# A change to a kernel

A Trainium2 kernel in raw Bass. Each change is traced through the code before it is run; then its result is given, and at the end why.

## The inputs

From the reference program:

~~~python
kernel_name = 'mk_gnn_preln_d2_gnn_r32_1899d2'
~~~

The reference program's inputs, by name, type and shape:

~~~text
x: float32 [3125, 64]
src: int32 [103125]
dst: int32 [103125]
edge_weight: float32 [103125]
L0_gnn_W0: float32 [64, 64]
L0_gnn_b0: float32 [64]
L0_gnn_W1: float32 [64, 64]
L0_gnn_b1: float32 [64]
L1_gnn_W1: float32 [128, 128]
L1_gnn_b1: float32 [128]
L1_gnn_W2: float32 [128, 64]
L1_gnn_b2: float32 [64]
~~~

## The kernel

This version passes the check below. Parts that the changes do not touch are left out, as marked.

~~~python
import concourse.bass as bass
from concourse import mybir
from contextlib import ExitStack
N = 3125
F = 64
HID = 128
E = 103125
PN = 125
NB = N // PN
TE = 128
GT = 16
GE = GT * TE
NG = -(-E // GE)
PAIRS = (NG - 1) // 2
AHEAD = 2
TILES = (NG + AHEAD) * GT
LAST = -(-(E - (NG - 1) * GE) // TE)
# ... lines 18 to 32 stand in the diff
    f32, bf16, i32 = mybir.dt.float32, mybir.dt.bfloat16, mybir.dt.int32
# ... lines 34 to 37 left out
    with ctx:
        def sb(name, shape, dt=f32):
            return ctx.enter_context(nc.sbuf_tensor(name, shape, dt))
        def sem(name):
            return ctx.enter_context(nc.semaphore(name))
# ... lines 43 to 60 stand in the diff
        w0_sb = sb("w0_sb", [F, F])
# ... lines 62 to 72 left out
        before = sb("before", [128, 128], bf16)
# ... lines 74 to 83 stand in the diff
        tabi = sb("tabi", [1, NG + AHEAD], i32)
        flag = sb("flag", [128, 6])
# ... lines 86 to 91 left out
        idx = [sb(f"idx{k}", [128, GT], i32) for k in range(2)]
# ... lines 93 to 98 stand in the diff
        def carve(words, dt=f32, parts=128):
            at[0] += words
            assert at[0] <= ARENA, at[0]
            view = arena[0:parts, at[0] - words:at[0]]
            return view if dt == f32 else view.bitcast(dt)
        BK = [carve(GT * NB // 2, bf16).rearrange("p (t b) -> p t b", b=NB) for _ in range(2)]
        BP = carve(GT * NB).rearrange("p (t b) -> p t b", b=NB)
        S1 = [carve(GT * NS // 2, bf16).rearrange("p (s t) -> p s t", t=GT) for _ in range(2)]
# ... lines 107 to 109 left out
        OD = carve(NB * W // 2, bf16).rearrange("p (w b) -> p w b", b=NB)
        WD = [[carve(NB * W // 2, bf16).rearrange("p (w b) -> p w b", b=NB) for _ in range(3)]
# ... lines 112 to 128 stand in the diff
        srcI = arena[:, TILES:2 * TILES].bitcast(i32)
        u = [arena[:, i * TILES:(i + 1) * TILES] for i in range(2, 6)]
        ui = arena[:, 6 * TILES:7 * TILES].bitcast(i32)
        PS = ctx.enter_context(nc.psum_tensor("PS", [128, 4096], f32))
        MU = PS[0:PN, 0:NB * F].rearrange("p (b f) -> p b f", b=NB)
        def bank(n):
            return PS[:, 512 * n:512 * n + 512]
# ... lines 136 to 146 stand in the diff
        consts_set = sem("consts_set")
        vec = sem("vec")
        asked, answered = sem("asked"), sem("answered")
        act = sem("act")
        base_ps, table_set = sem("base_ps"), sem("table_set")
        ranks_set, ranks_ps, ranks_checked = sem("ranks_set"), sem("ranks_ps"), sem("ranks_checked")
# ... lines 153 to 159 left out
        p_stored, q3_set, q_stored = sem("p_stored"), sem("q3_set"), sem("q_stored")
# ... lines 161 to 165 left out
        def counts(name, n=1):
            made = [sem(f"{name}{i}") for i in range(n)]
            loop_sems.extend(made)
            return made if n > 1 else made[0]
        def nth(i):
            return i + 1 + PRIMED
        primed = sem("primed")
        bucket_set, field_set, prefix_done, picked, rank_set, slot1_set, slots_done, slots_set = (
# ... lines 174 to 180 left out
        a_stored = sem("a_stored")
        a_in = [sem(f"a_in{k}") for k in range(2)]
        applied2, added2, counted, cdloc_set, cone_set = (counts(n) for n in (
            "applied2", "added2", "counted", "cdloc_set", "cone_set"))
        gathered = [sem(f"gathered{k}") for k in range(2)]
# ... lines 186 to 195 stand in the diff
            [counts(f"{n}{i}_") for i in range(3)] for n in (
                "any_rows", "any_dloc", "any_onehot", "any_sum", "any_added", "any_qidx"))
        qf_stored, any_cleared = sem("qf_stored"), sem("any_cleared")
        block = ctx.enter_context(nc.Block())
        def groups(eng, body):
            body(0, 0, 0)
# ... lines 202 to 207 stand in the diff
            eng.wait_ge(table_set if stage == 0 else ranks_checked, 1)
            return eng.value_load(oki[0:1, stage:stage + 1], min_val=0, max_val=1)
        @block.sync
        def _(sp):
# ... lines 212 to 214 left out
            sp.dma_start(yb[:, 0, :], b0.partition_broadcast(128)).then_inc(weights_in, 16)
            sp.dma_start(yb[:, 1, :], b1.partition_broadcast(128)).then_inc(weights_in, 16)
            sp.dma_start(b2b[:, :], eb2.partition_broadcast(128)).then_inc(weights_in, 16)
            sp.dma_start(w0_sb[:, :], w0T[:, :]).then_inc(weights_in, 16)
            sp.dma_start(w1_sb[:, :], w1T[:, :]).then_inc(weights_in, 16)
            sp.dma_start(W1a[:, :], W1[0:F, :]).then_inc(weights_in, 16)
# ... lines 221 to 234 stand in the diff
                             a_d[bass.ds(g, 1), :, :].rearrange("g p w -> (g p) w")).then_inc(a_in[k], 16)
            def any_indices(i):
                with sp.Fori(0, NG) as g:
                    sp.wait_ge(any_rows[i], nth(g - 1))
                    sp.dma_start(idx[0][:, :], src_t[:, bass.ds(g * GT, GT)]).then_inc(any_idx[i], 16)
            def store_table(l):
                sp.wait_ge(xt_set, l + 1)
# ... lines 242 to 247 stand in the diff
                with sp.If(fast == 0):
                    store_table(l)
                    any_indices(l)
                if l == 1:
                    with sp.If(fast == 1):
                        sp.wait_ge(xt_set, 2)
                        groups(sp, load_blocks)
            sp.wait_ge(p_set, 1)
# ... lines 256 to 285 stand in the diff
            sp.wait_ge(p_stored, 16)
            sp.wait_ge(q_tail, 16)
        @block.gpsimd
        def _(pool):
            pool.memset(ones[:, :], 1.0).then_inc(consts_set, 1)
            pool.memset(ident[:, :], 0.0).then_inc(consts_set, 1)
            pool.iota(rampi[:, :], [[1, 128]], base=0, channel_multiplier=0).then_inc(consts_set, 1)
            pool.iota(colpi[:, :], [[0, 1]], base=0, channel_multiplier=1).then_inc(consts_set, 1)
# ... lines 294 to 300 stand in the diff
                               base=-1, pattern=[[1, 128]], channel_multiplier=-1).then_inc(consts_set, 1)
            for s in loop_sems:
                pool.sem_inc(s, PRIMED)
            pool.sem_inc(primed, 1)
# ... lines 305 to 312 left out
            def any_gather(i, table, dest):
                with pool.Fori(0, NG) as g:
# ... lines 315 to 321 left out
                    if i == 2:
                        pool.wait_ge(any_qidx[i], nth(g))
                        pool.sem_inc(begun, 1)
                        for t in range(GT):
# ... lines 326 to 334 stand in the diff
                                            bass.IndirectOffsetOnAxis(ap=idx[k][:, t:t + 1], axis=0))\
                        .then_inc(gathered[k], 16)
# ... lines 337 to 346 left out
            pool.wait_ge(p_stored, 16)
            with pool.If(fast == 0):
# ... lines 349 to 355 stand in the diff
        LOG_FUNCS = [ACT.Sqrt, ACT.Sqrt, ACT.Ln]
        @block.scalar
        def _(sc):
# ... lines 359 to 368 left out
            def copy_ht():
                sc.wait_ge(ht_ps, 1)
                for c in range(0, NB, 4):
                    n = min(4, NB - c)
                    ps = PS[0:F, 128 * c:128 * c + 500][:, 0:PN * n].rearrange("f (b p) -> f b p", b=n)
                    last = nc.scalar.activation(HT[0:F, c:c + n, :], ps, ACT.Copy)
                return last
# ... lines 376 to 382 stand in the diff
                sc.wait_ge(applied, nth(g - 2))
                for c, bs in enumerate(CHUNKS):
# ... lines 385 to 393 stand in the diff
            for l in range(2):
                sc.wait_ge(mu_ps, l + 1)
# ... lines 396 to 399 left out
                if l == 0:
# ... lines 401 to 406 stand in the diff
                nc.scalar.activation(HT[0:F, :, :], aggT[0:F, 0:N].rearrange("f (p b) -> f b p", b=NB),
                                     ACT.Relu).then_inc(ht_set, 1)
# ... lines 409 to 413 left out
            for c in range(0, NB, 4):
                n = min(4, NB - c)
                ps = PS[0:F, 128 * c:128 * c + 500][:, 0:PN * n].rearrange("f (b p) -> f b p", b=n)
                last = nc.scalar.activation(HT[0:F, c:c + n, :], ps, ACT.Copy)
            last.then_inc(ht_set, 1)
            sc.wait_ge(p_ps, 1)
# ... lines 420 to 427 stand in the diff
                n = min(4, NB - c)
                ps = PS[:, 128 * c:128 * c + 500][:, 0:PN * n].rearrange("f (b p) -> f b p", b=n)
# ... lines 430 to 443 stand in the diff
            n_ask = [0]
            n_square = [0]
            def link(ins):
                n_vec[0] += 1
                ins.then_inc(vec, 1)
                ve.wait_ge(vec, n_vec[0])
# ... lines 450 to 463 left out
            def tt(o, i, j, op):
                link(ve.tensor_tensor(o, i, j, op))
            def ts(o, i, c1, op1, c2=None, op2=ALU.bypass):
                link(ve.tensor_scalar(o, i, c1, c2, op1, op2))
# ... lines 468 to 556 left out
                ve.tensor_tensor(A[:, :, :], A[:, :, :], wide(row(S)), ALU.mult).then_inc(xt_set, 1)
# ... lines 558 to 570 stand in the diff
            link(ve.tensor_copy(u[1], ui))
            link(ve.scalar_tensor_tensor(u[0], u[1], -float(NB), u[0], ALU.mult, ALU.add))
            ts(u[2], u[0], 0.0, ALU.is_lt)
            ts(u[3], u[0], float(NB), ALU.is_ge)
            tt(u[3], u[3], u[2], ALU.subtract)
            tt(u[1], u[1], u[3], ALU.add)
# ... lines 577 to 583 stand in the diff
               basef[:, :].unsqueeze(2).broadcast_to([128, NG + AHEAD, GT]), ALU.subtract)
            ve.tensor_copy(fieldT[:, :, 0], u[1])
# ... lines 586 to 592 left out
            ve.tensor_reduce(flag[:, 0:1], u[3], X, ALU.add).then_inc(norm_in, 1)
            ve.wait_ge(base_ps, 2)
# ... lines 595 to 600 stand in the diff
            ve.wait_ge(vec, n_vec[0])
            ve.sem_inc(norm_in, 1)
# ... lines 603 to 624 left out
            def rank_edges(g, k):
# ... lines 626 to 631 left out
                nc.vector.tensor_reduce(rankf[k][:, :], BP, X, ALU.add).then_inc(rank_set, 1)
                ve.wait_ge(rank_set, nth(g))
                ve.wait_ge(slots_done, nth(g - 2))
# ... lines 635 to 641 stand in the diff
                ve.wait_ge(slots_set, nth(g))
                ve.wait_ge(blocks_done[-1], nth(g - 2))
                nc.vector.tensor_tensor(OD, row_of[:, 1:1 + W, :],
                                        slots[k][:, 1, :].unsqueeze(1).broadcast_to([128, W, NB]),
                                        ALU.is_equal).then_inc(dst1_set, 1)
# ... lines 647 to 655 left out
            def add_sums(g):
                base = window(ve, g)
                ve.wait_ge(applied, nth(g))
                ve.wait_ge(added, nth(g - 1))
                win = aggT[0:F, bass.ds(base, W)]
# ... lines 661 to 679 left out
            def second_layer():
                def body(g, k, n):
# ... lines 682 to 689 left out
                    base = window(ve, g)
                    ve.wait_ge(applied2, nth(g))
                    ve.wait_ge(added2, 2 * g + PRIMED)
                    win = aggT[0:F, bass.ds(base, W)]
# ... lines 694 to 788 left out
            ve.sem_inc(norm_in, 1)
            link(ve.tensor_copy(row(Z), PS[0:PN, 3584:3584 + NB]))
            ts(row(Z), row(Z), 1.0, ALU.add, 1.0, ALU.max)
            link(ve.reciprocal(row(Z), row(Z)))
# ... lines 793 to 843 stand in the diff
            ve.wait_ge(fin_ps, 2)
            tt(A[:, :, :], MU, wide(row(Z)), ALU.mult)
            ve.tensor_tensor(A[:, :, :], A[:, :, :], x_sb[:, :, :], ALU.add).then_inc(fin_set, 1)
        @block.tensor
        def _(pe):
            mm = nc.tensor.matmul
# ... lines 850 to 856 left out
            def product(weights):
                for b in range(NB):
# ... lines 859 to 865 stand in the diff
            pe.wait_ge(norm_in, 1)
            mm(PS[:, 3072:3073], ones[:, :], flag[:, 0:1], start=True, stop=True).then_inc(base_ps, 1)
# ... lines 868 to 888 left out
            def blocks(g, k):
                pe.wait_ge(onehots_set, nth(g))
                for c, bs in enumerate(CHUNKS):
                    pe.wait_ge(blocks_set[c], nth(g - 1))
                    for i, b in enumerate(bs):
                        for part in range(3):
# ... lines 895 to 900 stand in the diff
                last.then_inc(done, 1)
            k_apply = [0]
            def first_body(g, k, n):
# ... lines 904 to 909 stand in the diff
# ... lines 910 to 931 left out
            for l in range(2):
                if l == 0:
                    fast = in_order(pe, 0)
                    with pe.If(fast == 1):
# ... lines 936 to 941 stand in the diff
                    mm(PS[:, 3072:3073], ones[:, :], flag[:, 3:4], start=True, stop=True).then_inc(ranks_ps, 1)
# ... lines 943 to 973 left out
            for c in range(0, NB, 4):
                n = min(4, NB - c)
                o = PS[:, 128 * c:128 * c + PN * n]
                mm(o, W1a[:, :], HT[0:F, c:c + n, :].rearrange("f b p -> f (b p)"), start=True, stop=False)
# ... lines 978 to 1008 stand in the diff
            for b in range(NB):
                last = mm(MU[:, b, :], RT[:, 0:N].rearrange("f (p b) -> f b p", b=NB)[:, b, :], W2_sb[:, :],
                          start=True, stop=True)
            last.then_inc(fin_ps, 1)
def kernel(**inputs):
# ... lines 1014 to 1019 left out
    dst_row, dst_t = tiles(inputs["dst"], -1)
# ... lines 1021 to 1038 left out
~~~

## The check

Each version is built for the chip and then run in the instruction-level simulator with its race detector on. The run must end, and the outputs must be finite and agree with the reference within bounds. A version can fail by a data race, a semaphore race, a deadlock, NaN or inf, wrong values, a read of memory that it has not written, or a refusal by the build. The simulator fills memory that was never written with NaN and refuses most reads of bytes that still belong to an earlier tile.

## Change 1, to the kernel above

~~~diff
--- before.py
+++ after.py
@@ -18,15 +18,18 @@
 NS = 128
 FIELDS = 5
 CB = 7
+ROUNDS = 7
+assert NG == 7 * ROUNDS + 2
 CHUNKS = [range(b, min(b + CB, NB)) for b in range(0, NB, CB)]
 W = 72
 NV = -(-N // W)
 NW = N + W
 PRIMED = 2
+QUADS = [range(b, min(b + 4, NB)) for b in range(0, NB, 4)]
 MIN_NORM = 1e-15
 MAXNORM = 1.0 - 0.004
 CLIP = 1.0 - 1e-07
-ARENA = 25200
+ARENA = 30600
 ARTANH = [1.0 / k for k in (13, 11, 9, 7, 5, 3)]
 SMALL = 0.3
 def gnn_kernel(nc, x, src_t, dst_t, w_t, dst_row, w0T, b0, w1T, b1, W1, eb1, W2, eb2, out):
@@ -43,18 +46,21 @@
         xt_d = nc.dram_tensor("xt_table", (N, F), f32, kind="Internal").ap()
         p_d = nc.dram_tensor("p_table", (N, HID), f32, kind="Internal").ap()
         qf_d = nc.dram_tensor("q_full", (N, HID), f32, kind="Internal").ap()
+        off_d = nc.dram_tensor("offset_rows", (NG, GE), bf16, kind="Internal").ap()
+        slot_d = nc.dram_tensor("slot_rows", (NG + AHEAD, 2 * NB * NS), bf16, kind="Internal").ap()
         a_d = nc.dram_tensor("adjacency", (NG, PN, NB * W), f32, kind="Internal").ap()
         q_d = nc.dram_tensor("q_table", (NW, 3 * HID), bf16, kind="Internal").ap()
         dstT = sb("dstT", [128, TILES])
         wT = sb("wT", [128, TILES])
         offT = sb("offT", [128, TILES])
-        fieldT = sb("fieldT", [128, TILES, FIELDS], bf16)
-        bktT = sb("bktT", [128, TILES], bf16)
         x_sb = sb("x_sb", [PN, NB, F])
         A = sb("A", [PN, NB, F])
-        B = sb("B", [PN, NB, F])
-        C = sb("C", [PN, NB, F])
-        HT = sb("HT", [F + 1, NB, PN])
+        Bw = sb("Bw", [128, NB * F])
+        Cw = sb("Cw", [128, NB * F])
+        HTw = sb("HTw", [128, NB * 128])
+        B = Bw[0:PN, :].rearrange("p (b f) -> p b f", b=NB)
+        C = Cw[0:PN, :].rearrange("p (b f) -> p b f", b=NB)
+        HT = HTw[0:F + 1, 0:NB * PN].rearrange("f (b p) -> f b p", b=NB)
         aggT = sb("aggT", [F + 1, NW])
         RT = sb("RT", [HID, NW])
         SQ = RT[0:F, 0:N].rearrange("f (b p) -> f b p", b=NB)
@@ -74,10 +80,10 @@
         rampi = sb("rampi", [128, 128], i32)
         ramp = sb("ramp", [128, 128])
         rampb = sb("rampb", [128, 128], bf16)
-        row_of = sb("row_of", [128, 128, NB], bf16)
-        slot_of = sb("slot_of", [128, NS, GT], bf16)
+        identb = sb("identb", [128, 128], bf16)
         colpi = sb("colpi", [128, 1], i32)
         colp = sb("colp", [128, 1])
+        colp1 = sb("colp1", [128, 1])
         vtabi = sb("vtabi", [128, NV], i32)
         vtab = sb("vtab", [128, NV])
         basef = sb("basef", [128, NG + AHEAD])
@@ -93,6 +99,8 @@
         dloc = [sb(f"dloc{k}", [128, GT]) for k in range(2)]
         rank = [sb(f"rank{k}", [128, GT], bf16) for k in range(2)]
         rankf = [sb(f"rankf{k}", [128, GT]) for k in range(2)]
+        slot_dst = sb("slot_dst", [128, NG + AHEAD, NB], bf16)
+        slot_row = [sb(f"slot_row{k}", [2 * NB, NS], bf16) for k in range(2)]
         slots = [sb(f"slots{k}", [128, FIELDS, NB], bf16) for k in range(2)]
         arena = sb("arena", [128, ARENA])
         at = [0]
@@ -112,17 +120,37 @@
               for _ in range(2)]
         AB = [carve(NB * W).rearrange("p (b w) -> p b w", w=W) for _ in range(2)]
         OC = [carve(GT * W // 2, bf16).rearrange("p (t w) -> p t w", w=W) for _ in range(2)]
+        fieldT = carve(TILES * FIELDS // 2, bf16).rearrange("p (t f) -> p t f", f=FIELDS)
+        bktT = carve(TILES // 2, bf16)
+        row_of = carve(NB * 64, bf16).rearrange("p (n b) -> p n b", b=NB)
+        slot_of = carve(NS * GT // 2, bf16).rearrange("p (s t) -> p s t", t=GT)
         at[0] = 0
-        PQ = carve(NB * HID, parts=PN).rearrange("p (b h) -> p b h", h=HID)
-        Q3 = carve(NB * 3 * HID // 2, bf16, PN).rearrange("p (b c h) -> p b c h", c=3, h=HID)
+        PQ = carve(NB * HID)[0:PN].rearrange("p (b h) -> p b h", h=HID)
+        P3 = carve(NB * 3 * HID // 2, bf16, PN).rearrange("p (b c h) -> p b c h", c=3, h=HID)
         GP = [carve(GT * HID).rearrange("p (t h) -> p t h", h=HID) for _ in range(2)]
+        early = at[0]
         H = [carve(GT * HID).rearrange("p (t h) -> p t h", h=HID) for _ in range(2)]
         O = [carve(GT * W).rearrange("p (t w) -> p t w", w=W) for _ in range(2)]
-        dbc = [carve(GE, i32, W) for _ in range(2)]
+        dbc = [carve(GE // 2, bf16, W) for _ in range(2)]
         OT = [carve(GE // 2, bf16, W) for _ in range(2)]
         qw = [carve(3 * HID // 2, bf16, W).rearrange("p (c h) -> p c h", h=HID) for _ in range(2)]
-        cloc = [carve(1, parts=W) for _ in range(2)]
-        RQ = arena[0:PN, NB * HID + NB * 3 * HID // 2:][:, 0:NB * HID].rearrange("p (b h) -> p b h", h=HID)
+        qs = [carve(3 * HID // 2, bf16, W).rearrange("p (c h) -> p c h", h=HID) for _ in range(2)]
+        OTs = [carve(NB * NS // 2, bf16, PN).rearrange("p (b s) -> p b s", s=NS) for _ in range(2)]
+        Os = [carve(NB * W).rearrange("p (b w) -> p b w", w=W) for _ in range(2)]
+        end = at[0]
+        OTd = [HTw[0:W, k * NB * NS // 2:(k + 1) * NB * NS // 2].bitcast(bf16).rearrange("p (b s) -> p b s", s=NS)
+               for k in range(2)]
+        src_bc, dst_bc = Bw[0:PN, :].bitcast(bf16), Cw[0:W, :].bitcast(bf16)
+        Hs = arena[:, 0:NB * HID].rearrange("p (b h) -> p b h", h=HID)
+        at[0] = early
+        Q3 = carve(NB * 3 * HID // 2, bf16, PN).rearrange("p (b c h) -> p b c h", c=3, h=HID)
+        assert at[0] <= early + 2 * GT * (HID + W)
+        at[0] = early + 2 * GT * (HID + W)
+        RQ = carve(NB * HID, parts=PN).rearrange("p (b h) -> p b h", h=HID)
+        at[0] = end - 2 * NB * W - NB * NS
+        QF = carve(NB * HID, parts=PN).rearrange("p (b h) -> p b h", h=HID)
+        row_i = arena[0:NG, 7 * TILES:7 * TILES + GE].bitcast(i32)
+        row_b = arena[0:NG, 7 * TILES + GE:7 * TILES + 3 * GE // 2].bitcast(bf16)
         G = GP[0][:, 0:GT // 2, :].rearrange("p t (a f) -> p (t a) f", a=2)
         M = H[0].rearrange("p t h -> p (t h)")[:, 0:GT * (F + 1)].rearrange("p (t f) -> p t f", t=GT)
         dstI = arena[:, 0:TILES].bitcast(i32)
@@ -136,11 +164,13 @@
         prefix_ps = bank(0)[:, 0:GT * NB].rearrange("p (t b) -> p t b", b=NB)
         slots_ps = bank(1)[:, 0:FIELDS * NB].rearrange("p (f b) -> p f b", b=NB)
         agg_ps = bank(2)[0:F, 0:W]
+        row_t_ps = bank(3)[0:2 * NB, 0:NS]
         cnt_ps = bank(3)[F:F + 1, 0:W]
         blocks_ps = [bank(4 + c)[:, 0:len(bs) * W].rearrange("p (b w) -> p b w", w=W)
                      for c, bs in enumerate(CHUNKS)]
         any_ps = bank(6)[:, 0:W]
-        r_ps = [bank(6 + k)[:, 0:W] for k in range(2)]
+        r_ps, rs_ps = bank(6)[:, 0:W], bank(7)[:, 0:W]
+        ts_ps = [bank(4 + i).rearrange("p (b h) -> p b h", h=HID) for i in range(2)]
         t_ps = [PS[:, 1024 * k:1024 * k + 1024].rearrange("p (t h) -> p t h", h=HID) for k in range(2)]
         row_ps = [PS[0:PN, 2048 + 512 * k:2048 + 512 * k + NB] for k in range(2)]
         edges_in, x_in, weights_in = sem("edges_in"), sem("x_in"), sem("weights_in")
@@ -186,10 +216,15 @@
         idx_in = [sem(f"idx_in{k}") for k in range(2)]
         dst_in = [sem(f"dst_in{k}") for k in range(2)]
         qwin_in = [sem(f"qwin_in{k}") for k in range(2)]
-        dloc_set, onehot_set, cloc_set, onehotT_set, t_done, t_added, relu_set, sum_done, sum_added = (
-            counts(n) for n in (
-                "dloc_set", "onehot_set", "cloc_set", "onehotT_set", "t_done", "t_added", "relu_set",
-                "sum_done", "sum_added"))
+        dloc_set, onehot_set, onehotT_set, t_done, t_added, relu_set, sum_done, rt_added = (
+            counts(n) for n in ("dloc_set", "onehot_set", "onehotT_set", "t_done", "t_added", "relu_set",
+                                "sum_done", "rt_added"))
+        slots_in = sem("slots_in")
+        src_onehot_set, s_onehots_set, s_t_done, s_relu_set, s_sum_done = (counts(n) for n in (
+            "src_onehot_set", "s_onehots_set", "s_t_done", "s_relu_set", "s_sum_done"))
+        row_done, row_set, row_saved = (counts(n) for n in ("row_done", "row_set", "row_saved"))
+        row_stored, off_in, off_set, off_stored, p3_set = (sem(n) for n in (
+            "row_stored", "off_in", "off_set", "off_stored", "p3_set"))
         any_idx, any_gathered, any_gathered_q = ([sem(f"{n}{i}") for i in range(3)] for n in (
             "any_idx", "any_gathered", "any_gathered_q"))
         any_rows, any_dloc, any_onehot, any_sum, any_added, any_qidx = (
@@ -202,6 +237,29 @@
             with eng.Fori(0, PAIRS) as j:
                 body(2 * j + 1, 1, j)
                 body(2 * j + 2, 0, j + 1)
+        def f_group(j, c):
+            return 7 * j + 2 * c
+        def s_group(j, c):
+            return 7 * j + 2 * c + 1
+        def f_added(j, c):
+            return 7 * j + (1, 3, 5, 6)[c]
+        def s_added(j, c):
+            return 7 * j + 2 * c
+        def back(j, c):
+            return (j, c - 1) if c else (j - 1, 3)
+        def ahead(j, c):
+            return (j, c + 1) if c < 3 else (j + 1, 0)
+        S_BUFFER = (0, 1, 0)
+        S_LAG = (1, 3, 2)
+        def s_ahead(j, c):
+            return {0: (j, 1), 1: (j, 2), 3: (j + 1, 0)}.get(c)
+        def rounds(eng, step):
+            for c in range(4):
+                step(0, c, c == 0, False)
+            with eng.Fori(1, ROUNDS) as j:
+                for c in range(4):
+                    step(j, c, False, False)
+            step(ROUNDS, 0, False, True)
         def window(eng, group):
             return eng.value_load(tabi[0:1, bass.ds(group, 1)], min_val=0, max_val=N - 1)
         def in_order(eng, stage):
@@ -221,14 +279,25 @@
             sp.dma_start(W1b[0:F, :], W1[F:2 * F, :]).then_inc(weights_in, 16)
             sp.dma_start(W1b[F:F + 1, :], eb1.partition_broadcast(1)).then_inc(weights_in, 16)
             sp.dma_start(W2_sb[:, :], W2[:, :]).then_inc(weights_in, 16)
-            sp.wait_ge(consts_set, 11)
+            sp.dma_start(row_i, dst_row[0:NG * GE].rearrange("(g e) -> g e", e=GE)).then_inc(off_in, 16)
+            sp.wait_ge(off_set, 1)
+            sp.dma_start(off_d[:, :], row_b).then_inc(off_stored, 16)
+            sp.wait_ge(consts_set, 13)
             sp.dma_start(q_d[N:NW, :], ZQ[:, :]).then_inc(q_tail, 16)
             def store_blocks(g, k, n):
                 sp.wait_ge(blocks_set[-1], nth(g))
                 sp.dma_start(a_d[bass.ds(g, 1), :, :].rearrange("g p w -> (g p) w"),
                              AB[k][0:PN].rearrange("p b w -> p (b w)")).then_inc(a_stored, 16)
+                store_rows(g + 1, 1 - k)
                 sp.wait_ge(a_stored, 16 * (g + 1))
                 sp.sem_inc(saved, 1)
+                sp.wait_ge(row_stored, 16 * (g + 2))
+                sp.sem_inc(row_saved, 1)
+            def store_rows(g, k):
+                sp.wait_ge(row_set, nth(g))
+                last = slot_d[bass.ds(g, 1), :]
+                sp.dma_start(last.rearrange("g (b s) -> (g b) s", s=NS), slot_row[k][:, :])\
+                    .then_inc(row_stored, 16)
             def load_blocks(g, k, n):
                 sp.wait_ge(applied2, nth(g - 2))
                 sp.dma_start(AB[k][0:PN].rearrange("p b w -> p (b w)"),
@@ -242,6 +311,10 @@
                 sp.dma_start(xt_d.rearrange("(p b) f -> p b f", b=NB), A[:, :, :]).then_inc(xt_stored, 16)
             fast = in_order(sp, 0)
             with sp.If(fast == 1):
+                sp.wait_ge(off_stored, 16)
+                store_rows(0, 0)
+                sp.wait_ge(row_stored, 16)
+                sp.sem_inc(row_saved, 1)
                 groups(sp, store_blocks)
             fast = in_order(sp, 1)
             for l in range(2):
@@ -256,30 +329,44 @@
             sp.dma_start(p_d.rearrange("(p b) f -> p b f", b=NB), PQ).then_inc(p_stored, 16)
             with sp.If(fast == 0):
                 sp.wait_ge(q_set, 1)
-                sp.dma_start(qf_d.rearrange("(p b) f -> p b f", b=NB), PQ).then_inc(qf_stored, 16)
+                sp.dma_start(qf_d.rearrange("(p b) f -> p b f", b=NB), QF).then_inc(qf_stored, 16)
                 any_indices(2)
                 sp.wait_ge(qf_stored, 16)
-            def load_windows(g, k):
-                sp.wait_ge(relu_set, nth(2 * (g - 2) + 1))
+            def load_edges(j, c):
+                i, k, g = 4 * j + c, c % 2, f_group(j, c)
+                sp.wait_ge(relu_set, nth(2 * (i - 2) + 1))
                 sp.dma_start(idx[k][:, :], src_t[:, bass.ds(g * GT, GT)]).then_inc(idx_in[k], 16)
                 base = window(sp, g)
-                sp.wait_ge(onehotT_set, nth(g - 2))
-                sp.dma_start(dbc[k], dst_row[bass.ds(g * GE, GE)].partition_broadcast(W)).then_inc(dst_in[k], 16)
-                sp.wait_ge(t_done, nth(2 * (g - 2) + 1))
+                sp.wait_ge(onehotT_set, nth(i - 2))
+                sp.dma_start(dbc[k], off_d[bass.ds(g, 1), :].rearrange("g e -> (g e)").partition_broadcast(W))\
+                    .then_inc(dst_in[k], 16)
+                sp.wait_ge(t_done, nth(2 * (i - 2) + 1))
                 sp.dma_start(qw[k].rearrange("p c h -> p (c h)"), q_d[bass.ds(base, W), :])\
                     .then_inc(qwin_in[k], 16)
+            def load_slots(j, c):
+                m, g = 3 * j + c, s_group(j, c)
+                row = slot_d[bass.ds(g, 1), :].rearrange("g s -> (g s)")
+                base = window(sp, g)
+                sp.wait_ge(s_onehots_set, nth(m - 1))
+                sp.dma_start(src_bc, row[0:NB * NS].partition_broadcast(PN)).then_inc(slots_in, 16)
+                sp.dma_start(dst_bc, row[NB * NS:2 * NB * NS].partition_broadcast(W)).then_inc(slots_in, 16)
+                sp.wait_ge(s_sum_done, nth(m - S_LAG[c]))
+                sp.dma_start(qs[S_BUFFER[c]].rearrange("p c h -> p (c h)"), q_d[bass.ds(base, W), :])\
+                    .then_inc(slots_in, 16)
+            def load_step(j, c, first, last):
+                if not last:
+                    if s_ahead(j, c):
+                        load_slots(*s_ahead(j, c))
+                    load_edges(*ahead(j, c))
             with sp.If(fast == 1):
                 sp.wait_ge(q3_set, 1)
                 sp.dma_start(q_d[0:N, :].rearrange("(p b) f -> p (b f)", b=NB),
                              Q3.rearrange("p b c f -> p (b c f)")).then_inc(q_stored, 16)
                 sp.wait_ge(q_stored, 16)
                 sp.wait_ge(q_tail, 16)
-                load_windows(0, 0)
-                load_windows(1, 1)
-                groups(sp, lambda g, k, n: load_windows(g + AHEAD, k))
-                for k in range(2):
-                    for s, uses in ((idx_in, 1), (dst_in, 1), (qwin_in, 1)):
-                        sp.wait_ge(s[k], 16 * (PAIRS + 2 - k))
+                load_slots(0, 0)
+                load_edges(0, 0)
+                rounds(sp, load_step)
             sp.wait_ge(fin_set, 1)
             sp.dma_start(out.rearrange("(p b) f -> p b f", b=NB), A[:, :, :]).then_inc(out_stored, 16)
             sp.wait_ge(out_stored, 16)
@@ -294,7 +381,10 @@
             pool.iota(vtabi[:, :], [[W, NV]], base=0, channel_multiplier=0).then_inc(consts_set, 1)
             pool.memset(onesb[:, :], 1.0).then_inc(consts_set, 1)
             pool.memset(before[:, :], 1.0).then_inc(consts_set, 1)
-            pool.wait_ge(consts_set, 9)
+            pool.memset(identb[:, :], 0.0).then_inc(consts_set, 1)
+            pool.wait_ge(consts_set, 10)
+            pool.affine_select(out=identb[:, :], in_=identb[:, :], compare_op=ALU.not_equal, fill=1.0,
+                               base=0, pattern=[[-1, 128]], channel_multiplier=1).then_inc(consts_set, 1)
             pool.affine_select(out=ident[:, :], in_=ident[:, :], compare_op=ALU.not_equal, fill=1.0,
                                base=0, pattern=[[-1, 128]], channel_multiplier=1).then_inc(consts_set, 1)
             pool.affine_select(out=before[:, :], in_=before[:, :], compare_op=ALU.is_ge, fill=0.0,
@@ -326,9 +416,10 @@
                             pool.indirect_dma_start(GP[1][:, t, :], None, qf_d[:, :],
                                                     bass.IndirectOffsetOnAxis(ap=idx[1][:, t:t + 1], axis=0))\
                                 .then_inc(any_gathered_q[i], 16)
-            def gather(g, k, n):
-                pool.wait_ge(idx_in[k], 16 * (n + 1))
-                pool.wait_ge(relu_set, nth(2 * (g - 2) + 1))
+            def gather(j, c, first, last):
+                i, k = 4 * j + c, c % 2
+                pool.wait_ge(idx_in[k], 8 * (i - k) + 16)
+                pool.wait_ge(relu_set, nth(2 * (i - 2) + 1))
                 pool.sem_inc(begun, 1)
                 for t in range(GT):
                     pool.indirect_dma_start(GP[k][:, t, :], None, p_d[:, :],
@@ -349,7 +440,7 @@
                 pool.wait_ge(qf_stored, 16)
                 any_gather(2, p_d, GP[0])
             with pool.If(fast == 1):
-                groups(pool, gather)
+                rounds(pool, gather)
         Y_FUNCS = [ACT.Sqrt, ACT.Tanh, ACT.Sqrt]
         EXP_FUNCS = [ACT.Sqrt, ACT.Tanh, ACT.Sqrt]
         LINEAR_FUNCS = [ACT.Sqrt, ACT.Ln, ACT.Sqrt, ACT.Tanh, ACT.Sqrt]
@@ -376,7 +467,12 @@
             def take_slots(g, k):
                 sc.wait_ge(slots_done, nth(g))
                 sc.wait_ge(onehots_set, nth(g - 2))
+                nc.scalar.activation(slot_dst[:, bass.ds(g, 1), :], slots_ps[:, 1:2, :], ACT.Copy)
                 nc.scalar.activation(slots[k][:, :, :], slots_ps, ACT.Copy).then_inc(slots_set, 1)
+            def take_rows(g, k):
+                sc.wait_ge(row_done, nth(g))
+                sc.wait_ge(row_saved, nth(g - 2))
+                nc.scalar.activation(slot_row[k][:, :], row_t_ps, ACT.Copy).then_inc(row_set, 1)
             def evict(g, k, n):
                 take_slots(g + 1, 1 - k)
                 sc.wait_ge(saved, nth(g - 2))
@@ -385,9 +481,10 @@
                     sc.wait_ge(blocks_done[c], nth(g))
                     nc.scalar.activation(AB[k][:, bs[0]:bs[-1] + 1, :], blocks_ps[c], ACT.Copy)\
                         .then_inc(blocks_set[c], 1)
+                take_rows(g + 1, 1 - k)
             answer([ACT.Sqrt])
             sc.wait_ge(primed, 1)
-            sc.wait_ge(consts_set, 11)
+            sc.wait_ge(consts_set, 13)
             copy_ht().then_inc(ht_set, 1)
             answer(Y_FUNCS)
             answer(EXP_FUNCS)
@@ -401,6 +498,7 @@
                     fast = in_order(sc, 0)
                     with sc.If(fast == 1):
                         take_slots(0, 0)
+                        take_rows(0, 0)
                         groups(sc, evict)
                     fast = in_order(sc, 1)
                 sc.wait_ge(sq_set, 2 * l + 1)
@@ -420,8 +518,7 @@
             nc.scalar.activation(PQ, PS[0:PN, 0:NB * HID].rearrange("p (b h) -> p b h", b=NB),
                                  ACT.Copy).then_inc(p_set, 1)
             sc.wait_ge(q_ps, 1)
-            sc.wait_ge(p_stored, 16)
-            nc.scalar.activation(PQ, PS[0:PN, 0:NB * HID].rearrange("p (b h) -> p b h", b=NB),
+            nc.scalar.activation(QF, PS[0:PN, 0:NB * HID].rearrange("p (b h) -> p b h", b=NB),
                                  ACT.Copy).then_inc(q_set, 1)
             sc.wait_ge(self_ps, 1)
             for c in range(0, NB, 4):
@@ -430,14 +527,30 @@
                 last = nc.scalar.activation(RT[:, 0:N].rearrange("f (p b) -> f b p", b=NB)[:, c:c + n, :],
                                             ps, ACT.Relu)
             last.then_inc(self_set, 1)
-            def relu_messages(g, k, n):
-                sc.wait_ge(sum_done, nth(g - 2))
+            def relu_gathered(j, c):
+                i, k = 4 * j + c, c % 2
+                sc.wait_ge(sum_done, nth(i - 2))
                 for half in range(2):
-                    sc.wait_ge(t_added, nth(2 * g + half))
+                    sc.wait_ge(t_added, nth(2 * i + half))
                     part = slice(8 * half, 8 * half + 8)
                     nc.scalar.activation(H[k][:, part, :], GP[k][:, part, :], ACT.Relu).then_inc(relu_set, 1)
+            def relu_slots(j, c):
+                m = 3 * j + c
+                sc.wait_ge(s_sum_done, nth(m - 1))
+                for q, bs in enumerate(QUADS):
+                    sc.wait_ge(s_t_done, nth(len(QUADS) * m + q))
+                    nc.scalar.activation(Hs[:, bs[0]:bs[-1] + 1, :], ts_ps[q % 2][:, 0:len(bs), :], ACT.Relu)\
+                        .then_inc(s_relu_set, 1)
+            def relu_step(j, c, first, last):
+                if not first:
+                    relu_gathered(*back(j, c))
+                if c < 3:
+                    relu_slots(j, c)
             with sc.If(fast == 1):
-                groups(sc, relu_messages)
+                sc.wait_ge(q_stored, 16)
+                sc.wait_ge(p3_set, 1)
+                rounds(sc, relu_step)
+                relu_gathered(ROUNDS, 0)
         @block.vector
         def _(ve):
             n_vec = [0]
@@ -558,13 +671,14 @@
             ve.memset(HT[F:F + 1, :, :], 1.0).then_inc(consts_set, 1)
             ve.memset(ZQ[:, :], 0.0).then_inc(consts_set, 1)
             ve.wait_ge(edges_in, 48)
-            ve.wait_ge(consts_set, 11)
+            ve.wait_ge(consts_set, 13)
             link(ve.tensor_copy(dstT[:, :], dstI))
             ve.tensor_copy(ramp[:, :], rampi[:, :])
             link(ve.tensor_copy(rampb[:, :], rampi[:, :]))
-            ve.tensor_copy(row_of[:, :, :], rampb[:, :].unsqueeze(2).broadcast_to([128, 128, NB]))
-            ve.tensor_copy(slot_of[:, :, :], rampb[:, 0:NS].unsqueeze(2).broadcast_to([128, NS, GT]))
+            ve.tensor_copy(row_of, rampb[:, :].unsqueeze(2).broadcast_to([128, 128, NB]))
+            ve.tensor_copy(slot_of, rampb[:, 0:NS].unsqueeze(2).broadcast_to([128, NS, GT]))
             ve.tensor_copy(colp[:, :], colpi[:, :])
+            ve.tensor_scalar(colp1[:, :], colpi[:, :], 1.0, None, ALU.add)
             link(ve.tensor_copy(vtab[:, :], vtabi[:, :]))
             link(ve.tensor_copy(u[0], srcI))
             ts(ui, u[0], 1.0 / NB, ALU.mult)
@@ -577,7 +691,11 @@
             link(ve.scalar_tensor_tensor(u[0], u[3], -float(NB), u[0], ALU.mult, ALU.add))
             ts(u[2], dstT[:, :], 0.0, ALU.is_ge)
             link(ve.scalar_tensor_tensor(u[0], u[0], 1.0, u[2], ALU.add, ALU.mult))
-            ts(bktT[:, :], u[0], -1.0, ALU.add)
+            ts(bktT, u[0], -1.0, ALU.add)
+            ve.wait_ge(off_in, 16)
+            ts(flag[0:NG, 5:6], row_i[:, 0:1], 0.0, ALU.max)
+            ve.tensor_scalar(row_b, row_i, flag[0:NG, 5:6], None, ALU.subtract).then_inc(off_set, 1)
+            ve.wait_ge(off_set, 1)
             ve.wait_ge(base_ps, 1)
             link(ve.tensor_scalar(basef[:, :], PS[:, 3584:3584 + NG + AHEAD], 0.0, None, ALU.max))
             tt(offT[:, :].rearrange("p (g t) -> p g t", t=GT), dstT[:, :].rearrange("p (g t) -> p g t", t=GT),
@@ -595,6 +713,7 @@
             link(ve.tensor_scalar(flag[:, 1:2], PS[:, 3072:3073], float(E), None, ALU.is_equal))
             link(ve.tensor_copy(oki[0:1, 0:1], flag[0:1, 1:2]))
             link(ve.memset(rmax[:, :], 0.0))
+            ve.wait_ge(off_stored, 16)
             ve.tensor_copy(tabi[0:1, :], basef[0:1, :]).then_inc(table_set, 1)
             ve.wait_ge(x_in, 16)
             layer_norm(A[:, :, :], x_sb[:, :, :])
@@ -635,7 +754,7 @@
                 nc.vector.tensor_copy(rank[k][:, :], rankf[k][:, :]).then_inc(rankb_set, 1)
                 nc.vector.tensor_tensor(rmax[:, :], rmax[:, :], rankf[k][:, :], ALU.max)
                 ve.wait_ge(rankb_set, nth(g))
-                nc.vector.tensor_tensor(S1[k], slot_of[:, :, :],
+                nc.vector.tensor_tensor(S1[k], slot_of,
                                         rank[k][:, :].unsqueeze(1).broadcast_to([128, NS, GT]),
                                         ALU.is_equal).then_inc(slot1_set, 1)
             def slot_onehots(g, k):
@@ -793,51 +912,80 @@
             tt(x_sb[:, :, :], x_sb[:, :, :], b2b[P_, :].unsqueeze(1).broadcast_to([PN, NB, F]), ALU.add)
             link(ve.memset(RT[:, N:NW], 0.0))
             ve.wait_ge(q_set, 1)
-            link(ve.tensor_copy(Q3[:, :, 0, :], PQ))
-            tt(RQ, PQ, Q3[:, :, 0, :], ALU.subtract)
+            link(ve.tensor_copy(Q3[:, :, 0, :], QF))
+            tt(RQ, QF, Q3[:, :, 0, :], ALU.subtract)
             link(ve.tensor_copy(Q3[:, :, 1, :], RQ))
             tt(RQ, RQ, Q3[:, :, 1, :], ALU.subtract)
             ve.tensor_copy(Q3[:, :, 2, :], RQ).then_inc(q3_set, 1)
             ve.wait_ge(q3_set, 1)
+            ve.wait_ge(p_stored, 16)
+            link(ve.tensor_copy(P3[:, :, 0, :], PQ))
+            tt(PQ, PQ, P3[:, :, 0, :], ALU.subtract)
+            link(ve.tensor_copy(P3[:, :, 1, :], PQ))
+            tt(PQ, PQ, P3[:, :, 1, :], ALU.subtract)
+            ve.tensor_copy(P3[:, :, 2, :], PQ).then_inc(p3_set, 1)
+            ve.wait_ge(p3_set, 1)
             ve.wait_ge(self_set, 1)
-            def destinations(g, k, n):
-                ve.wait_ge(onehot_set, nth(g - 2))
+            def destinations(j, c):
+                i, k, g = 4 * j + c, c % 2, f_group(j, c)
+                ve.wait_ge(onehot_set, nth(i - 2))
                 nc.vector.tensor_copy(dloc[k][:, :], offT[:, bass.ds(g * GT, GT)]).then_inc(dloc_set, 1)
-                ve.wait_ge(onehotT_set, nth(g - 2))
-                nc.vector.tensor_scalar(cloc[k], colp[0:W, :], basef[0:W, bass.ds(g, 1)], None,
-                                        ALU.add).then_inc(cloc_set, 1)
-                ve.wait_ge(dloc_set, nth(g))
-                ve.wait_ge(sum_done, nth(g - 2))
+                ve.wait_ge(dloc_set, nth(i))
+                ve.wait_ge(sum_done, nth(i - 2))
                 nc.vector.tensor_tensor(O[k], ramp[:, 0:W].unsqueeze(1).broadcast_to([128, GT, W]),
                                         dloc[k][:, :].unsqueeze(2).broadcast_to([128, GT, W]),
                                         ALU.is_equal).then_inc(onehot_set, 1)
-                ve.wait_ge(dst_in[k], 16 * (n + 1))
-                ve.wait_ge(cloc_set, nth(g))
-                ve.wait_ge(t_done, nth(2 * (g - 2) + 1))
-                nc.vector.tensor_scalar(OT[k], dbc[k], cloc[k], None, ALU.is_equal).then_inc(onehotT_set, 1)
-            def add_q(g, k, n):
-                ve.wait_ge(gathered[k], 16 * GT * (n + 1))
+                ve.wait_ge(dst_in[k], 8 * (i - k) + 16)
+                ve.wait_ge(t_done, nth(2 * (i - 2) + 1))
+                nc.vector.tensor_scalar(OT[k], dbc[k], colp[0:W, :], None, ALU.is_equal)\
+                    .then_inc(onehotT_set, 1)
+            def slot_rows(j, c):
+                m, k, g = 3 * j + c, S_BUFFER[c], s_group(j, c)
+                ve.wait_ge(slots_in, 48 * (m + 1))
+                ve.wait_ge(s_sum_done, nth(m - S_LAG[c]))
+                nc.vector.tensor_scalar(OTs[k].rearrange("p b s -> p (b s)"), src_bc, colp[0:PN, :], None,
+                                        ALU.is_equal)
+                nc.vector.tensor_scalar(OTd[k].rearrange("p b s -> p (b s)"), dst_bc, colp1[0:W, :], None,
+                                        ALU.is_equal)
+                nc.vector.tensor_tensor(Os[k], ramp[:, 1:1 + W].unsqueeze(1).broadcast_to([128, NB, W]),
+                                        slot_dst[:, bass.ds(g, 1), :].rearrange("p g b -> p (g b)")
+                                        .unsqueeze(2).broadcast_to([128, NB, W]),
+                                        ALU.is_equal).then_inc(s_onehots_set, 1)
+            def add_q(j, c):
+                i, k = 4 * j + c, c % 2
+                ve.wait_ge(gathered[k], 8 * GT * (i - k) + 16 * GT)
                 for half in range(2):
-                    ve.wait_ge(t_done, nth(2 * g + half))
+                    ve.wait_ge(t_done, nth(2 * i + half))
                     part = GP[k][:, 8 * half:8 * half + 8, :]
                     nc.vector.tensor_tensor(part, part, t_ps[half], ALU.add).then_inc(t_added, 1)
-            def add_messages(g, k):
+            def add_messages(g, q, ps):
                 base = window(ve, g)
-                ve.wait_ge(sum_done, nth(g))
-                ve.wait_ge(sum_added, nth(g - 1))
+                ve.wait_ge(rt_added, nth(q - 1))
                 win = RT[:, bass.ds(base, W)]
-                nc.vector.tensor_tensor(win, win, r_ps[k], ALU.add).then_inc(sum_added, 1)
+                nc.vector.tensor_tensor(win, win, ps, ALU.add).then_inc(rt_added, 1)
+            def add_gathered(j, c):
+                ve.wait_ge(sum_done, nth(4 * j + c))
+                add_messages(f_group(j, c), f_added(j, c), r_ps)
+            def add_slots(j, c):
+                ve.wait_ge(s_sum_done, nth(3 * j + c))
+                add_messages(s_group(j, c), s_added(j, c), rs_ps)
+            def add_step(j, c, first, last):
+                if c > 0:
+                    add_slots(j, c - 1)
+                if not last:
+                    if s_ahead(j, c):
+                        slot_rows(*s_ahead(j, c))
+                    destinations(*ahead(j, c))
+                if not first:
+                    add_gathered(*back(j, c))
+                add_q(j, c)
             with ve.If(fast == 1):
-                destinations(0, 0, 0)
-                destinations(1, 1, 0)
-                add_q(0, 0, 0)
-                with ve.Fori(0, PAIRS) as j:
-                    for g, k, n in ((2 * j + 1, 1, j), (2 * j + 2, 0, j + 1)):
-                        destinations(g + 1, 1 - k, n + (1 if k else 0))
-                        add_q(g, k, n)
-                        add_messages(g - 1, 1 - k)
-                add_messages(NG - 1, (NG - 1) % 2)
-                ve.wait_ge(sum_added, nth(NG - 1))
+                slot_rows(0, 0)
+                destinations(0, 0)
+                rounds(ve, add_step)
+                add_slots(ROUNDS, 0)
+                add_gathered(ROUNDS, 0)
+                ve.wait_ge(rt_added, nth(f_added(ROUNDS, 0)))
             with ve.If(fast == 0):
                 any_order(2)
             ve.sem_inc(fin_ps, 1)
@@ -859,7 +1007,7 @@
                     last = mm(MU[:, b, :], HT[0:F, b, :], weights, start=True, stop=True)
                 return last
             pe.wait_ge(edges_in, 48)
-            pe.wait_ge(consts_set, 11)
+            pe.wait_ge(consts_set, 13)
             pe.wait_ge(vec, 1)
             mm(PS[:, 3584:3584 + NG + AHEAD], ones[0:1, :], dstT[0:1, :].rearrange("p (g t) -> p g t", t=GT)[:, :, 0],
                start=True, stop=True).then_inc(base_ps, 1)
@@ -895,6 +1043,11 @@
                             last = mm(blocks_ps[c][:, i, :], OS[k][:, :, b], WD[k][part][:, :, b],
                                       start=(part == 0), stop=(part == 2))
                     last.then_inc(blocks_done[c], 1)
+            def slot_rows(g, k):
+                pe.wait_ge(slots_set, nth(g))
+                pe.wait_ge(row_set, nth(g - 1))
+                mm(row_t_ps, slots[k][:, 0:2, :].rearrange("p f b -> p (f b)"), identb[:, :], start=True, stop=True)\
+                    .then_inc(row_done, 1)
             def apply(done):
                 for b in range(NB):
                     last = mm(agg_ps, A[:, b, :], AB[k_apply[0]][0:PN, b, :], start=(b == 0), stop=(b == NB - 1))
@@ -904,6 +1057,7 @@
                 prefix(g + 2, k)
                 fill_slots(g + 1, 1 - k)
                 blocks(g, k)
+                slot_rows(g + 1, 1 - k)
                 pe.wait_ge(blocks_set[-1], nth(g))
                 pe.wait_ge(added, nth(g - 1))
                 k_apply[0] = k
@@ -936,6 +1090,7 @@
                         prefix(0, 0)
                         prefix(1, 1)
                         fill_slots(0, 0)
+                        slot_rows(0, 0)
                         pe.wait_ge(xt_set, 1)
                         groups(pe, first_body)
                     pe.wait_ge(ranks_set, 1)
@@ -978,31 +1133,67 @@
                 last = mm(o, W1b[:, :], HT[:, c:c + n, :].rearrange("f b p -> f (b p)"), start=False, stop=True)
             last.then_inc(self_ps, 1)
             pe.wait_ge(self_set, 1)
-            def spread_q(g, k, n):
-                pe.wait_ge(onehotT_set, nth(g))
-                pe.wait_ge(qwin_in[k], 16 * (n + 1))
+            def spread_q(j, c):
+                i, k = 4 * j + c, c % 2
+                pe.wait_ge(onehotT_set, nth(i))
+                pe.wait_ge(qwin_in[k], 8 * (i - k) + 16)
                 for half in range(2):
-                    pe.wait_ge(t_added, nth(2 * (g - 1) + half))
-                    for i in range(8):
-                        t = 8 * half + i
-                        for c in range(3):
-                            last = mm(t_ps[half][:, i, :], OT[k][:, TE * t:TE * t + TE], qw[k][:, c, :],
-                                      start=(c == 0), stop=(c == 2))
+                    pe.wait_ge(t_added, nth(2 * (i - 1) + half))
+                    for e in range(8):
+                        t = 8 * half + e
+                        for part in range(3):
+                            last = mm(t_ps[half][:, e, :], OT[k][:, TE * t:TE * t + TE], qw[k][:, part, :],
+                                      start=(part == 0), stop=(part == 2))
                     last.then_inc(t_done, 1)
-            def sum_messages(g, k):
-                pe.wait_ge(onehot_set, nth(g))
-                pe.wait_ge(relu_set, nth(2 * g + 1))
-                pe.wait_ge(sum_added, nth(g - 2))
+            def sum_gathered(j, c):
+                i, k = 4 * j + c, c % 2
+                pe.wait_ge(onehot_set, nth(i))
+                pe.wait_ge(relu_set, nth(2 * i + 1))
+                if not (isinstance(j, int) and i == 0):
+                    pe.wait_ge(rt_added, nth(f_added(*back(j, c))))
                 for t in range(GT):
-                    last = mm(r_ps[k], H[k][:, t, :], O[k][:, t, :], start=(t == 0), stop=(t == GT - 1))
+                    last = mm(r_ps, H[k][:, t, :], O[k][:, t, :], start=(t == 0), stop=(t == GT - 1))
                 last.then_inc(sum_done, 1)
+            def spread_slots(j, c, q):
+                m, k, n = 3 * j + c, S_BUFFER[c], len(QUADS)
+                if q == 0:
+                    pe.wait_ge(s_onehots_set, nth(m))
+                    pe.wait_ge(slots_in, 48 * (m + 1))
+                pe.wait_ge(s_relu_set, nth(n * m + (q - 2 if q > 1 else -1)))
+                for i, b in enumerate(QUADS[q]):
+                    for part in range(3):
+                        mm(ts_ps[q % 2][:, i, :], OTs[k][:, b, :], P3[:, b, part, :], start=(part == 0), stop=False)
+                    for part in range(3):
+                        last = mm(ts_ps[q % 2][:, i, :], OTd[k][:, b, :], qs[k][:, part, :],
+                                  start=False, stop=(part == 2))
+                last.then_inc(s_t_done, 1)
+            def sum_slots(j, c, q):
+                m, k, n = 3 * j + c, S_BUFFER[c], len(QUADS)
+                if q == 0 and not (isinstance(j, int) and m == 0):
+                    pe.wait_ge(rt_added, nth(s_added(j, c - 1) if c else s_added(j - 1, 2)))
+                pe.wait_ge(s_relu_set, nth(n * m + q))
+                for b in QUADS[q]:
+                    last = mm(rs_ps, Hs[:, b, :], Os[k][:, b, :], start=(b == 0), stop=(b == NB - 1))
+                if q == n - 1:
+                    last.then_inc(s_sum_done, 1)
+            def sum_step(j, c, first, last):
+                if c < 3:
+                    for q in range(4):
+                        spread_slots(j, c, q)
+                        if q:
+                            sum_slots(j, c, q - 1)
+                if not first:
+                    sum_gathered(*back(j, c))
+                spread_q(j, c)
+                if c < 3:
+                    for q in range(4, len(QUADS)):
+                        spread_slots(j, c, q)
+                        sum_slots(j, c, q - 1)
+                    sum_slots(j, c, len(QUADS) - 1)
             with pe.If(fast == 1):
-                spread_q(0, 0, 0)
-                with pe.Fori(0, PAIRS) as j:
-                    for g, k, n in ((2 * j + 1, 1, j), (2 * j + 2, 0, j + 1)):
-                        spread_q(g, k, n)
-                        sum_messages(g - 1, 1 - k)
-                sum_messages(NG - 1, (NG - 1) % 2)
+                pe.wait_ge(p3_set, 1)
+                rounds(pe, sum_step)
+                sum_gathered(ROUNDS, 0)
             with pe.If(fast == 0):
                 any_order(2)
             pe.wait_ge(fin_ps, 1)
~~~

### Trace

1. The hunks, in order.
- Constants: `ROUNDS`, `QUADS`, `ARENA` 25200 to 30600.
- DRAM `off_d`, `slot_d`. `fieldT`, `bktT`, `row_of`, `slot_of` move into the arena. `B`, `C`, `HT` become views of `Bw`, `Cw`, `HTw`.
- New `identb`, `colp1`, `slot_dst`, `slot_row`.
- Second arena layout: `P3`, `qs`, `OTs`, `Os`, `QF`, `Hs`, `OTd`, `src_bc`, `dst_bc`, `row_i`, `row_b`; `Q3` and `RQ` move.
- PSUM: `row_t_ps` in bank 3, `ts_ps` in banks 4 and 5, `r_ps` in bank 6, `rs_ps` in bank 7.
- Semaphores, round helpers, and new steps on all five engines. `consts_set` target goes 11 to 13.

2. Counts. 103125 edges over 2048 give `NG` = 51 = 7*7+2, and `TILES` = 848. `f_group` gives 0, 2, 4, 6 and `s_group` 1, 3, 5 per round. Rounds 0 to 6 cover 0..48, and `step(ROUNDS, 0, ...)` covers 49 and 50. Every group is taken once.

3. `consts_set`: eight pool setups, including `identb`, plus the vector memsets of `HT` and `ZQ`, make 10, the new wait. Three `affine_select` calls make 13. The count closes.

4. Arena, second layout in words: PQ 0–3200, P3 –8000, GP –12096, H –16192, O –18496, dbc –20544, OT –22592, qw –22976, qs –23360, OTs –26560, Os –30160, under 30600. Q3 is 12096–16896, RQ 18496–21696, QF 23360–26560. In the first layout the printed carves before `fieldT` already reach 13900; `row_b` ends at 7*848+3072 = 9008. The prologue scratch does not meet `fieldT`.

5. SBUF space. Arena 122400 bytes, x_sb/A/Bw/Cw 25600, HTw 12800, aggT and RT 25576, three edge tables 10176: 196552. Visible and inferred small buffers add about 13 KB, near 209900 against about 212,800. The moved tables free 20672 bytes against 21600 of arena growth, with about 3.7 KB of other additions. Some declarations are left out, so the total cannot be closed exactly; printed lines show no overflow.

6. Does `O[0]` (16192–17344) overwrite `Q3` while its store to `q_d` runs? The vector engine writes `O[0]` in `destinations(0, 0)`, after `slot_rows(0, 0)`, which waits `slots_in` 48. SP issues those three DMAs only after `sp.wait_ge(q_stored, 16)`. `H` is written by ScalarE, which waits `q_stored` itself. `dbc` over `RQ` follows `q3_set`; `OT` and `OTs` over `RQ` and `QF` are vector after vector, behind `ve.wait_ge(q3_set, 1)`. Ordered.

7. `Hs` lies over PQ. ScalarE waits `p3_set`, set after the last vector access of PQ; the vector engine overwrites PQ only after `p_stored`. `OTd` lies over HT, last read by the self products; the vector engine waits `self_set`. `src_bc` and `dst_bc` lie over B and C; SP writes them after `q3_set`, past the vector work on them. All 128 partitions of `Hs` are written, since `OTs` gives M = 128.

8. `row_i`: written by DMA before `off_in` 16, read after it; `row_b` is stored after `off_set`. Could pass one overwrite `row_b` during the store? `ve.wait_ge(off_stored, 16)` precedes `table_set`, on which the fast and general paths depend. Offsets 0..71 are exact in bf16, while padding is negative and large values do not round into range.

9. Slot rows in pass one. `slots[k][:, 0:2, :]` (K=128, M=50) against `identb` yields [50, 128]. Does ScalarE overwrite `slots[k]` for group g while TensorE still reads g-2? `take_rows(g-2)` waits `row_done` and stands before `take_slots(g)` in ScalarE's order. `row_t_ps` is rewritten after `row_set` of g-1. `slot_row[k]` is reused after `row_saved` of g-2; SP raises that after `row_stored` 16*(g-1), rows 0..g-2. One store is in flight on that semaphore.

10. Bank 3 also holds `cnt_ps` at partition 64, quadrant 2, against quadrants 0 and 1 for `row_t_ps`. The Trainium skill's PSUM page says different quadrants of one bank neither collide nor share cleared bits. MU's reads of bank 3 are of the same product whose banks 0 and 1 `prefix` and `fill_slots` already reuse; the exact wait is in left-out lines, but `slot_rows(0, 0)` runs later still, behind `slots_set`.

11. Round order for `rt_added`: trips (0,1), (0,2), (0,3), (1,0) give slots 0, gathered 1, slots 2, gathered 3, slots 4, gathered 5, gathered 6. A middle round repeats from 7j. At the end gathered(6,3) is 48, slots(7,0) 49, gathered(7,0) 50. These equal `f_added` and `s_added`.

12. Buffers. `S_BUFFER` (0,1,0): c=0 follows m-1, c=1 follows m-3, c=2 follows m-2, matching `S_LAG`. `slots_in` reaches 48*(m+1); load m+1 waits `s_onehots_set` of m, which already consumed that count, so no increment can stand in for another. For i=5, k=1, `8 * (i - k) + 16` = 48, the third use. `gathered` is 16 times that.

13. Deadlock? At trip i the vector engine's `destinations(ahead)` waits `sum_done` of i-1, which TensorE signals in the same trip. Before it TensorE needs `s_relu_set`, hence ScalarE's `relu_gathered(back)`, fed by the vector's previous `add_q`. It also needs `rt_added` of the previous slots, done at the start of the vector's trip. SP's `load_edges(ahead)` needs `t_done` and `relu_set` of i-1, both earlier. Nothing points back.

14. PSUM in the loop. `ts_ps` has seven quads per group; q waits relu q-2, and q=0 waits all relus of m-1, so bank 4 used at q=6 and next q=0 is safe. `rs_ps` accumulates alone in bank 7 and `r_ps` in bank 6; each restarts after its own `rt_added`. `t_ps` halves hold banks 0–1 and 2–3, guarded by `t_added`. `first_mm` in one bank touches no open group in another.

15. Values. Slot field 1 carries offset+1: `OTd` compares with `colp1`, `Os` with `ramp[:, 1:1 + W]`. An empty slot has zero in `Os`, so its finite `Hs` row adds nothing. Three bf16 parts keep P and Q near fp32.

16. The removed final waits of SP covered `idx_in`, `dst_in`, `qwin_in`; GpSimd, VectorE and TensorE wait on every one of those counts. `src_onehot_set` is unused and harmless.

17. Weighing: no ordering fault is found. The riskiest new access is `O[0]` over `Q3`, closed by `slots_in` behind `sp.wait_ge(q_stored, 16)`. Remaining doubt is SBUF space and left-out lines. The forecast is that the version passes.

Verdict before the run: it passes the check (chance of passing: 78 in 100).

### Result

The version passed the check.

## Why change 1 passed

A near version failed with a data race:

~~~text
RaceCondition: Single-core race (core 0)
WRITE(arena) without proper synchronization with prior op READ(arena) that updates off_stored to 16, but this WRITE only waited on off_stored >= 0. The prior op is SDMA packets on HWDGE queue of SP (qSPDynamicHW) engines 0,1,2 (#14 on engine 0).
Prior Instruction I-67 :  SP DMACopy wait:S[off_set]>=1 out=[dt.bfloat16@offset_rows_set:[[2048, 51], [1, 2048]]] in=[dt.bfloat16@arena_set+15968:[[61200, 51], [1, 2048]]] queue=qSPDynamicHW mode=Copy oob_is_err=True cce_op=AluOpType.bypass single_packet=False ant_dge_precooked=True  update:S[off_stored]+=16
[cut]
~~~

From that version to this one:

~~~diff
--- before.py
+++ after.py
@@ -165,5 +165,5 @@
         slots_ps = bank(1)[:, 0:FIELDS * NB].rearrange("p (f b) -> p f b", b=NB)
         agg_ps = bank(2)[0:F, 0:W]
-        row_t_ps = bank(3)[0:2 * NB, 0:NS // 2].bitcast(bf16)
+        row_t_ps = bank(3)[0:2 * NB, 0:NS]
         cnt_ps = bank(3)[F:F + 1, 0:W]
         blocks_ps = [bank(4 + c)[:, 0:len(bs) * W].rearrange("p (b w) -> p b w", w=W)
@@ -714,4 +714,5 @@
             link(ve.tensor_copy(oki[0:1, 0:1], flag[0:1, 1:2]))
             link(ve.memset(rmax[:, :], 0.0))
+            ve.wait_ge(off_stored, 16)
             ve.tensor_copy(tabi[0:1, :], basef[0:1, :]).then_inc(table_set, 1)
             ve.wait_ge(x_in, 16)
@@ -1046,5 +1047,5 @@
                 pe.wait_ge(slots_set, nth(g))
                 pe.wait_ge(row_set, nth(g - 1))
-                nc.tensor.transpose(row_t_ps, slots[k][:, 0:2, :].rearrange("p f b -> p (f b)"), identb[:, :])\
+                mm(row_t_ps, slots[k][:, 0:2, :].rearrange("p f b -> p (f b)"), identb[:, :], start=True, stop=True)\
                     .then_inc(row_done, 1)
             def apply(done):
~~~

The easiest place to break is `row_b`. It lies in the arena at words 7984 to 9008, and the first-layout carves reach at least word 13900, so a first-pass buffer reuses those words. SP reads `row_b` by DMA into `off_d`. The vector engine's `ve.wait_ge(off_set, 1)` shows only that `row_b` was written, not that the DMA has finished reading it.

The line that holds is `ve.wait_ge(off_stored, 16)`, placed just before `ve.tensor_copy(tabi[0:1, :], basef[0:1, :]).then_inc(table_set, 1)`. Later vector writes follow it in program order. An engine that branches through `in_order(…, 0)` waits on `table_set`, so it inherits the order.

The near version lacks that wait. Its message names I-67, SP's read at `arena_set+15968`. That is 7984 words times two bf16 elements, so it is `row_b`. The message says the write "only waited on off_stored >= 0". The writing instruction is cut off; likely it fills a first-layout buffer.

The rule comes from the message, and the Trainium skill's DMA page agrees: only the full 16 on the completion semaphore means the transfer has finished. Before that, the write could change offsets still being copied. The simulator pass says nothing about a chip; not run there.

The trace in hindsight. Step 8 decided it: it asked whether pass one could overwrite `row_b` during the store, and quoted `ve.wait_ge(off_stored, 16)` before `table_set`. Step 17 ranked `O[0]` over `Q3` as riskiest; the near run shows the `row_b` reuse was the place that broke. The recounts agree: 13 for `consts_set`, `row_b` ending at 9008, `Os` ending at 30160, third-use count 48. Step 5 left the SBUF total open, and the build settles that it fits. Step 10 on MU and parts of step 4 rested on left-out lines; the run reported no conflict there. Step 13's absence of a deadlock is confirmed in the simulator.

To carry over. When a scratch view in a shared arena is the source of a DMA store, check that the engines reusing those bytes wait, directly or through a later semaphore, for the store's full completion count and not only for the count that allowed the store to start.
